# A change to a kernel

A Trainium2 kernel in raw Bass. Each change is traced through the code before it is run; then its result is given, and at the end why.

## The inputs

The reference program's inputs, by name, type and shape:

~~~text
L0_attn_x: float32 [8, 1024, 256]
L0_attn_Wq: float32 [256, 256]
L0_attn_bq: float32 [256]
L0_attn_Wk: float32 [256, 256]
L0_attn_bk: float32 [256]
L0_attn_Wv: float32 [256, 256]
L0_attn_bv: float32 [256]
L0_attn_Wo: float32 [256, 256]
L0_attn_bo: float32 [256]
L0_ffn_wqkv: float32 [2, 256, 1536]
L0_ffn_q_scale: float32 [2, 64]
L0_ffn_k_scale: float32 [2, 64]
L0_ffn_wo: float32 [2, 512, 256]
L0_ffn_ln_g: float32 [2, 256]
L0_ffn_ln_b: float32 [2, 256]
L0_ffn_w1: float32 [2, 256, 1364]
L0_ffn_b1: float32 [2, 1364]
L0_ffn_w2: float32 [2, 682, 256]
L0_ffn_b2: float32 [2, 256]
L0_c: float32 [8, 256]
L0_wmod: float32 [256, 1536]
~~~

## The kernel

This version passes the check below. Parts that the changes do not touch are left out, as marked.

~~~python
from contextlib import ExitStack
from functools import partial
import numpy as np
import concourse.bass as bass
from concourse import mybir
F32 = mybir.dt.float32
BF16 = mybir.dt.bfloat16
I32 = mybir.dt.int32
ALU = mybir.AluOpType
ACT = mybir.ActivationFunctionType
AX = mybir.AxisListType
P = 128
D = 256
KC = D // P
STREAMS = 2
AH, AD = 16, 16
AG = P // AD
QUARTERS = 4
AV = AD + 1
DEPTH, LH, LD = 2, 8, 64
INNER = LH * LD
PAIRS = LH // 2
LV = LD + 1
HID = 682
HC = -(-HID // P)
LAST = HID - (HC - 1) * P
WINDOW = 128
MASKED = -1e30
EPS_LN, EPS_DEN = 1e-5, 1e-6
MAGIC = float(0x5F3759DF)
FILLS_A = [("z", 0), ("qk", 1), ("v", 2), ("phi", 3),
# ... lines 32 to 38 stand in the diff
    for key, bank in [(("A", k), b) for k, b in FILLS_A] + [((l, k), b) for l in range(DEPTH) for k, b in FILLS_L]:
        turn[key] = (bank, count[bank])
        count[bank] += 1
    return turn, count
TURN, FILLS = bank_turns()
STEPS_A = ["norm_a", "turn_z_a", "project_a", "turn_phi", "scores", "numerators", "turn_o_a", "out_a", "modulate"]
ATTEND_BESIDE_FFN = [
    (0, "turn_k"), (0, "turn_q"), (1, "norm"), (0, "sim0"), (0, "sim1"), (1, "turn_z"), (0, "exp0"), (0, "exp1"),
    (1, "widen0"), (0, "turn_p0"), (0, "sim2"), (0, "exp2"), (0, "turn_p1"), (0, "weigh0"), (1, "widen1"),
    (0, "sim3"), (0, "exp3"), (0, "turn_p2"), (0, "weigh1"), (1, "gelu0"), (1, "widen2"), (1, "gelu1"), (1, "gelu2"),
    (0, "turn_p3"), (0, "weigh2"), (1, "narrow"), (0, "weigh3"), (1, "turn_x"), (1, "project_k"), (0, "turn_o"),
    (1, "project_q"), (0, "project_o"), (1, "rotate_q"), (1, "project_v")]
TO_ATTENTION = ("turn_x", "project_k", "project_q", "project_v")
TO_LINEAR = {"widen1": "norm_a", "turn_x": "turn_z_a", "project_k": "project_a"}
ATTEND_BESIDE_LINEAR = [
    (0, "turn_x"), (1, "norm_a"), (0, "project_k"), (0, "project_q"), (0, "rotate_q"), (1, "turn_z_a"),
    (0, "project_v"), (1, "project_a"), (0, "turn_k"), (0, "turn_q"), (0, "sim0"), (0, "exp0"), (1, "turn_phi"),
    (0, "sim1"), (0, "exp1"), (0, "turn_p0"), (0, "sim2"), (0, "exp2"), (1, "scores"), (0, "turn_p1"), (0, "weigh0"),
# ... lines 57 to 63 left out
def issue_order():
    order = [(s, step, 0) for s, step in ATTEND_BESIDE_LINEAR]
# ... lines 66 to 83 left out
def adaln_block(nc, x, waT, woaT, ba, bo, wqkv, qs, ks, wo, ln_g, ln_b, w1, b1, w2, b2, cT, wmod,
                rotary, ident, causal, blockdiag, window, out):
    B = cT.shape[1]
    STREAM_TILES = out.shape[1]
    ROUNDS = B // STREAMS
    TILES = STREAM_TILES // ROUNDS
    mod_dram = nc.dram_tensor("mod_rows", (B + STREAMS, 6 * D), F32, kind="Internal").ap()
    with ExitStack() as ctx:
        def sb(name, shape, dt=F32):
            return ctx.enter_context(nc.sbuf_tensor(name, shape, dt))
        def sem(name):
            return ctx.enter_context(nc.semaphore(name))
        def each(make, name, *a):
            return [make(f"{name}_{s}", *a) for s in range(STREAMS)]
        WA = sb("WA", [P, KC, 3 * D])
        WOA = sb("WOA", [P, KC, D])
        WQKV = sb("WQKV", [P, DEPTH, KC, 3 * INNER])
        WO = sb("WO", [P, DEPTH, INNER // P, D])
        W1 = sb("W1", [P, DEPTH, KC, 2 * HID])
# ... lines 103 to 106 left out
        B1 = sb("B1", [P, DEPTH * 2 * HC])
        LN = sb("LN", [P, 2 * DEPTH * KC])
        ROT = sb("ROT", [P, DEPTH, TILES, 2, 2, LD])
        IDENT = sb("IDENT", [P, P])
        IDENTB = sb("IDENTB", [P, P], BF16)
# ... lines 112 to 118 stand in the diff
        mod = each(sb, "mod", [P, 4 * D])
        modT = each(sb, "modT", [P, 2 * KC])
# ... lines 121 to 129 stand in the diff
        KCOL, QCOL, LNCOL = (0, 3 * LH + 2), (LH, 2 * LH + 2), (2 * LH + 1, 2 * LH)
# ... lines 131 to 143 stand in the diff
            assert at + n <= SCRATCH
            names = " ".join("abcd"[:len(shape)])
            sizes = dict(zip("bcd", shape[1:]))
            return [t[:, at:at + n].rearrange(f"p ({names}) -> p {names}", **sizes) for t in scratch]
        qkb = carve(0, 2 * AH, AD)
        ex = carve(512, 2 * AH, AD)
        below = carve(1024, 2 * AH, AD)
        spreadq = carve(0, KC, AG, P)
        t0 = carve(0, AH * AV)
        branch = carve(512, D)
# ... lines 154 to 166 stand in the diff
        oT = carve(2560, INNER // P, P)
        gl = carve(0, HC, P)
        hid = carve(768, HC, P)
        xb = carve(1536, D)
        bank = [[ctx.enter_context(nc.psum_tensor(f"bank_{s}_{b}", [P, 512], F32)) for b in range(4)]
                for s in range(STREAMS)]
        filled = [[sem(f"filled_{s}_{b}") for b in range(4)] for s in range(STREAMS)]
        drained = [[sem(f"drained_{s}_{b}") for b in range(4)] for s in range(STREAMS)]
        modulation_loaded, weights_loaded, rotary_loaded = sem("modulation_loaded"), sem("weights_loaded"), sem("rotary_loaded")
        silu_ready, gate_step, modrow_full, modrow_ready, mod_stored = (
            sem("silu_ready"), sem("gate_step"), sem("modrow_full"), sem("modrow_ready"), sem("mod_stored"))
        consts_ready, factors_ready = sem("consts_ready"), sem("factors_ready")
        xin_loaded, mod_loaded, tails_zeroed, state_zeroed = (
            each(sem, "xin_loaded"), each(sem, "mod_loaded"), each(sem, "tails_zeroed"), each(sem, "state_zeroed"))
        spread_by_scalar, spread_by_vector = each(sem, "spread_by_scalar"), each(sem, "spread_by_vector")
        chain = sem("vector_chain")
        z_ready = each(sem, "z_ready")
        exp_ready, below_ready, phi_ready, state_ready, x1_ready, xl_ready, y_ready, y_stored = (
            each(sem, "exp_ready"), each(sem, "below_ready"), each(sem, "phi_ready"), each(sem, "state_ready"),
            each(sem, "x1_ready"), each(sem, "xl_ready"), each(sem, "y_ready"), each(sem, "y_stored"))
        squares_ready = each(sem, "squares_ready")
# ... lines 188 to 198 stand in the diff
            b, turn = TURN[key]
            eng.wait_ge(drained[s][b], n[s] * FILLS[b] + (turn + AHEAD))
        def wait_filled(eng, s, n, key):
            b, turn = TURN[key]
            eng.wait_ge(filled[s][b], n[s] * FILLS[b] + (turn + 1))
        def wait_drained(eng, s, n, key):
            b, turn = TURN[key]
            eng.wait_ge(drained[s][b], n[s] * FILLS[b] + (turn + 1 + AHEAD))
        def fill(s, key):
            return filled[s][TURN[key][0]]
# ... lines 209 to 224 stand in the diff
            return eng.snap(reg, min_val=0, max_val=most)
        def run_passes(eng, one_pass, begin_batch=None):
            def place(j, i, last):
                n = j * TILES + i
                ns = [own(eng, n, STREAM_TILES - 1) for s in range(STREAMS)]
                iis = [i if last else own(eng, i, TILES - 1) for s in range(STREAMS)]
                return ORDER, ns, iis, [own(eng, n + 1, STREAM_TILES), ns[1]], [j + 1 if last else j, j], last
            one_pass(FIRST, [0, 0], [0, 0], [0, 0], [0, 0], True)
            with eng.Fori(0, ROUNDS) as j:
                if begin_batch:
                    begin_batch(j)
                with eng.Fori(0, TILES - 1) as i:
                    one_pass(*place(j, i, False))
                one_pass(*place(j, TILES - 1, True))
        def issue(order, steps):
            for s, step, l in order:
                if step in steps:
                    steps[step](s, l)
        block = ctx.enter_context(nc.Block())
        @block.sync
        def _(sp):
            count = [0]
            def load(dst, src):
                sp.dma_start(dst, src).then_inc(weights_loaded, 16)
                count[0] += 1
            sp.dma_start(crow.rearrange("p (c b) -> p c b", c=KC), cT.rearrange("(c p) b -> p c b", p=P)).then_inc(modulation_loaded, 16)
# ... lines 251 to 279 left out
            sp.dma_start(mod_dram[B:B + STREAMS], modrow[0:STREAMS]).then_inc(mod_stored, 16)
            def one_pass(order, n, i, na, ja, next_batch):
                def prefetch(s, l):
                    sp.wait_ge(x1_ready[s], na[s] + 1)
                    sp.dma_start(xin[s][:], x[s, bass.ds(na[s] + 1, 1)].rearrange("o p d -> (o p) d")).then_inc(xin_loaded[s], 16)
                def last_token(s, l):
                    if l == 0:
                        sp.wait_ge(tails_zeroed[s], ja[1] + 1)
                        sp.wait_ge(tail_saved[s], ja[1] * (TILES * 16 * DEPTH) + (i[s] * (16 * DEPTH) + AHEAD))
# ... lines 289 to 292 left out
                def shift_tokens(s, l):
# ... lines 294 to 296 left out
                    sp.dma_start(tailrow[s][:, l], xl[s][P - 1:P, P:D]).then_inc(tail_saved[s], 16)
                def store(s, l):
                    if l == DEPTH - 1:
                        sp.wait_ge(y_ready[s], n[s] + (1 + AHEAD))
                        sp.dma_start(out[s, bass.ds(n[s], 1)].rearrange("o p d -> (o p) d"), y[s][:]).then_inc(y_stored[s], 16)
                issue(order, {"out_a": prefetch, "turn_q": last_token, "project_o": shift_tokens, "narrow": store})
            run_passes(sp, one_pass)
            for s in range(STREAMS):
                sp.wait_ge(y_stored[s], 16 * STREAM_TILES + AHEAD)
                sp.wait_ge(xin_loaded[s], 16 * (STREAM_TILES + (2 if s == 0 else 1)))
                sp.wait_ge(tail_saved[s], 16 * DEPTH * STREAM_TILES + AHEAD)
        @block.tensor
        def _(pe):
            def project(s, n, key, lhsT, rhs, cols, rows=P):
                wait_free(pe, s, n, key)
                for c in range(len(lhsT)):
                    mm = nc.tensor.matmul(held(s, key)[0:rows, 0:cols], lhsT[c], rhs[c],
                                          start=(c == 0), stop=(c == len(lhsT) - 1))
                mm.then_inc(fill(s, key), 1)
            def turn(s, n, key, blocks):
                wait_free(pe, s, n, key)
                for k, b in enumerate(blocks):
                    mm = nc.tensor.transpose(held(s, key)[:, k * P:(k + 1) * P], b, IDENT[:])
                mm.then_inc(fill(s, key), 1)
# ... lines 321 to 324 left out
            for k in range(3):
                for c in range(KC):
                    mm = nc.tensor.matmul(bank[0][k][0:B, :], srow[:, c * B:(c + 1) * B], WM[c][:, k * 512:(k + 1) * 512],
                                          start=(c == 0), stop=(c == KC - 1))
                mm.then_inc(modrow_full, 1)
            pe.wait_ge(weights_loaded, 16 * WEIGHT_LOADS)
            pe.wait_ge(consts_ready, NCONST)
            pe.wait_ge(modrow_ready, 6)
            def one_pass(order, n, i, na, ja, next_batch):
# ... lines 334 to 344 left out
                def a_scores(s, l):
                    wait_drained(pe, s, na, ("A", "phi"))
                    for m in range(QUARTERS):
# ... lines 348 to 353 left out
                        nc.tensor.matmul(held(s, key)[:], phiT[s][:, 1, c], spreadq[s][:, c, g:g + AG // 2].rearrange("p g t -> p (g t)"),
                                         start=True, stop=True).then_inc(fill(s, key), 1)
                def a_numerators(s, l):
                    key = ("A", "num")
                    wait_free(pe, s, na, key)
                    pe.wait_ge(state_ready[s], na[s] + AHEAD)
# ... lines 360 to 366 left out
                    for h in range(AH):
                        if h % (AH // QUARTERS) == 0:
                            wait_drained(pe, s, na, ("A", f"score{h // (AH // QUARTERS)}"))
                        mm = nc.tensor.matmul(acc[:, h * AV:(h + 1) * AV], sm[s][:, h], v1[s][:, h],
                                              start=False, stop=(h == AH - 1), skip_group_check=True)
                    mm.then_inc(fill(s, key), 1)
                    key = ("A", "kv")
                    wait_free(pe, s, na, key)
                    for c in range(KC):
                        mm = nc.tensor.matmul(held(s, key)[:, c * w:(c + 1) * w], phi[s][:, 1, c * P:(c + 1) * P],
                                              v1[s][:, c * AG:(c + 1) * AG].rearrange("p h d -> p (h d)"), start=True, stop=True)
                    mm.then_inc(fill(s, key), 1)
# ... lines 379 to 382 left out
                def a_out(s, l):
                    wait_drained(pe, s, na, ("A", "o"))
                    project(s, na, ("A", "wo"), [oaT[s][:, c] for c in range(KC)], [WOA[:, c] for c in range(KC)], D)
# ... lines 386 to 391 left out
                def project_qkv(key, s, l):
                    wait_drained(pe, s, n, (l, "x"))
                    xs = [zT[s][:, c, 0:P] for c in range(KC)]
                    k = "qkv".index(key)
                    project(s, n, (l, key), xs, [WQKV[:, l, c, k * INNER:(k + 1) * INNER] for c in range(KC)], INNER)
                def turn_q(s, l):
                    pe.wait_ge(q_ready[s], n[s] * DEPTH + (l + 1))
                    turn(s, n, (l, "qT"), [qk[s][:, 0, p] for p in range(PAIRS)])
# ... lines 400 to 419 stand in the diff
                def weigh_v(p, s, l):
                    key = (l, f"o{p // 2}")
# ... lines 422 to 434 stand in the diff
                    wait_drained(pe, s, n, (l, "o1"))
                    turn(s, n, (l, "o"), [on[s][:, c] for c in range(INNER // P)])
                def project_o(s, l):
                    wait_drained(pe, s, n, (l, "o"))
                    project(s, n, (l, "wo"), [oT[s][:, c] for c in range(INNER // P)], [WO[:, l, c] for c in range(INNER // P)], D)
                def turn_z(s, l):
                    pe.wait_ge(z_ready[s], n[s] * 3 + (2 + l))
                    turn(s, n, (l, "z"), halves(z[s]))
                def widen(m, s, l):
# ... lines 444 to 446 left out
                    for k in range(2):
                        rows = LAST if 2 * m + k == HC - 1 else P
                        for g in range(2):
                            at = g * HID + (2 * m + k) * P
                            for c in range(KC):
                                mm = nc.tensor.matmul(held(s, key)[0:rows, (2 * k + g) * P:(2 * k + g + 1) * P],
                                                      W1[:, l, c, at:at + rows], zT[s][:, c, 0:P],
                                                      start=(c == 0), stop=(c == KC - 1))
                    mm.then_inc(fill(s, key), 1)
                def narrow(s, l):
                    key = (l, "w2")
                    wait_free(pe, s, n, key)
                    for m in range(HC):
                        if m % 2 == 0:
                            wait_drained(pe, s, n, (l, f"ag{m // 2}"))
                        rows = LAST if m == HC - 1 else P
                        mm = nc.tensor.matmul(held(s, key)[:, 0:D], hid[s][0:rows, m], W2[0:rows, l, m],
                                              start=(m == 0), stop=(m == HC - 1))
                    mm.then_inc(fill(s, key), 1)
                steps = {"turn_z_a": a_turn_z, "project_a": a_project, "turn_phi": a_turn_phi, "scores": a_scores,
                         "numerators": a_numerators, "turn_o_a": a_turn_o, "out_a": a_out,
                         "turn_x": turn_x, "turn_q": turn_q, "turn_k": turn_k, "turn_o": turn_o,
# ... lines 469 to 475 stand in the diff
        @block.scalar
        def _(act):
            act.wait_ge(modulation_loaded, 48)
            nc.scalar.activation(srow, crow, ACT.Silu).then_inc(silu_ready, 1)
            act.wait_ge(weights_loaded, 16 * WEIGHT_LOADS)
            act.wait_ge(consts_ready, NCONST)
            act.wait_ge(mod_stored, 32)
            def copy(dst, src):
                return nc.scalar.activation(dst, src, ACT.Copy)
            def load_modulation(s, j):
                act.wait_ge(y_ready[s], j * TILES + AHEAD)
                row = mod_dram[bass.ds(j * STREAMS + s, 1)]
                act.dma_start(mod[s][:], row[:, 2 * D:].partition_broadcast(P).rearrange("p o d -> p (o d)")).then_inc(mod_loaded[s], 16)
                with nc.allow_non_contiguous_dma(reason="two rows of 256 for each batch element, one to a partition"):
# ... lines 490 to 494 left out
            def one_pass(order, n, i, na, ja, next_batch):
                def affine_z(s, n, key, scale, bias):
                    wait_filled(act, s, n, key)
                    for c in range(KC):
                        ins = nc.scalar.activation(zT[s][:, c, 0:P], held(s, key)[:, c * P:(c + 1) * P], ACT.Identity,
                                                   scale=scale[c], bias=bias[c])
                    ins.then_inc(drain(s, key), 1)
# ... lines 502 to 510 left out
                def a_phiT(s, l):
                    key = ("A", "phi")
                    wait_filled(act, s, na, key)
                    copy(phiT[s].rearrange("p q c t -> p (q c t)"), held(s, key)[:]).then_inc(drain(s, key), 1)
                    wait_drained(act, s, na, key)
                    for g in range(0, AG, 2):
                        ins = nc.scalar.activation(spreadq[s][:, :, g], phiT[s][:, 0], ACT.Copy, scale=BLOCKDIAG[:, g * AV:g * AV + 1])
                        if g % (AG // 2) == AG // 2 - 2:
                            ins.then_inc(spread_by_scalar[s], 1)
                def a_oT(s, l):
                    wait_filled(act, s, na, ("A", "o"))
                    copy(oaT[s].rearrange("p c t -> p (c t)"), held(s, ("A", "o"))[:, 0:D]).then_inc(drain(s, ("A", "o")), 1)
                def shift_x(s, l):
                    key = (l, "x")
                    wait_filled(act, s, n, key)
                    copy(zT[s][:, 1, 0:1], tailcol[s][:, l:l + 1]).then_inc(tail_used[s], 1)
                    copy(zT[s][:, 0, 0:P], held(s, key)[:, 0:P])
                    copy(zT[s][:, 1, 1:P + 1], held(s, key)[:, P:2 * P])
                    act.wait_ge(tail_used[s], n[s] * DEPTH + (l + 1))
                    copy(tailcol[s][:, l:l + 1], held(s, key)[:, 2 * P - 1:2 * P]).then_inc(drain(s, key), 1)
                def squares(q, s, l):
                    key = (l, "qk"[q])
                    wait_filled(act, s, n, key)
                    nc.scalar.activation(sq[s][:, q].rearrange("p h d -> p (h d)"), held(s, key)[:],
# ... lines 535 to 557 stand in the diff
                    ins.then_inc(drain(s, key), 1)
                def turned_p(p, s, l):
                    key = (l, f"p{p}")
                    wait_filled(act, s, n, key)
                    copy(pT[s][:, p % 2].rearrange("p a t -> p (a t)"), held(s, key)[:]).then_inc(drain(s, key), 1)
                def affine(s, l):
                    g = (l * 2) * KC
                    affine_z(s, n, (l, "z"), [LN[:, g + c:g + c + 1] for c in range(KC)],
                             [LN[:, g + KC + c:g + KC + c + 1] for c in range(KC)])
                def gelus(pair, s, l):
                    for m in (2 * pair, 2 * pair + 1):
                        key = (l, f"ag{m // 2}")
                        if m % 2 == 0:
                            wait_filled(act, s, n, key)
                        rows = LAST if m == HC - 1 else P
                        b = (l * 2 + 1) * HC + m
                        at = (2 * (m % 2) + 1) * P
                        nc.scalar.activation(gl[s][0:rows, m], held(s, key)[0:rows, at:at + P], ACT.Gelu,
# ... lines 576 to 583 stand in the diff
                issue(order, steps)
            run_passes(act, one_pass, begin_batch)
        @block.vector
        def _(dve):
            V = nc.vector
            V.memset(ZERO[:], 0.0).then_inc(consts_ready, 1)
# ... lines 590 to 599 stand in the diff
                dst = modrow[:, k * D:(k + 1) * D]
                if k in (0, 3):
                    V.tensor_copy(dst, src).then_inc(modrow_ready, 1)
                elif k in (1, 4):
                    V.tensor_scalar(dst, src, 1.0, None, ALU.add).then_inc(modrow_ready, 1)
                else:
# ... lines 606 to 608 left out
                    V.tensor_scalar(modtmp[:, 0:D], src, 0.0, 2.0, ALU.is_ge, ALU.mult).then_inc(gate_step, 1)
                    V.tensor_scalar(modtmp[:, D:2 * D], src, -1.0, 0.25, ALU.mult, ALU.max).then_inc(gate_step, 1)
                    dve.wait_ge(gate_step, before + 2)
                    V.tensor_tensor(modtmp[:, D:2 * D], src, modtmp[:, D:2 * D], ALU.max).then_inc(gate_step, 1)
                    dve.wait_ge(gate_step, before + 3)
                    V.scalar_tensor_tensor(out=dst, in0=modtmp[:, 0:D], scalar=-1.0, in1=modtmp[:, D:2 * D],
                                           op0=ALU.add, op1=ALU.mult).then_inc(modrow_ready, 1)
# ... lines 616 to 626 stand in the diff
                V.memset(state[1][:], 0.0).then_inc(state_zeroed[1], 1)
                for s in range(STREAMS):
                    dve.wait_ge(tail_saved[s], j * (16 * DEPTH * TILES) + AHEAD)
                    V.memset(tailcol[s][:], 0.0)
                    V.memset(tailrow[s][:], 0.0).then_inc(tails_zeroed[s], 1)
            def one_pass(order, n, i, na, ja, next_batch):
                links = [0 if order is FIRST else CHAIN_FIRST]
                def link(ins):
                    links[0] += 1
                    ins.then_inc(chain, 1)
                    dve.wait_ge(chain, n[0] * CHAIN + links[0])
                def first_guess(cols):
                    v, r = (RS[:, a, cols] for a in range(2))
                    link(V.tensor_scalar(r.bitcast(I32), v.bitcast(I32), -0.5, MAGIC, ALU.mult, ALU.add))
                def rsqrt(cols, ready=None):
                    first_guess(cols)
                    v, r, t = (RS[:, a, cols] for a in range(3))
                    for k in range(3):
                        link(V.tensor_tensor(t, r, r, ALU.mult))
                        link(V.scalar_tensor_tensor(out=t, in0=t, scalar=-0.5, in1=v, op0=ALU.mult, op1=ALU.mult))
                        ins = V.scalar_tensor_tensor(out=r, in0=t, scalar=1.5, in1=r, op0=ALU.add, op1=ALU.mult)
                        if ready and k == 2:
                            ins.then_inc(ready, 1)
                        else:
                            link(ins)
                def variance(s, parts, between=None):
                    for k, part in enumerate(parts):
                        if k == 1:
                            between()
                        ins = V.bn_stats(st[s][:, k], part)
# ... lines 657 to 660 left out
                def scaled(s, parts):
                    at = 0
                    for part in parts:
                        w = part.shape[1]
                        ins = V.tensor_scalar(z[s][:, at:at + w], part, mv[s][:, 0:1], RS[:, 1, LNCOL[s]:LNCOL[s] + 1],
# ... lines 666 to 682 left out
                def a_bias(s, l):
                    wait_filled(dve, s, na, ("A", "qk"))
                    V.tensor_tensor(qkb[s].rearrange("p h d -> p (h d)"), held(s, ("A", "qk"))[:], BA[:, 0:2 * D],
                                    ALU.add).then_inc(drain(s, ("A", "qk")), 1)
# ... lines 687 to 689 left out
                    V.tensor_tensor(v1[s][:, :, 0:AD], held(s, ("A", "v"))[:, 0:D].rearrange("p (h d) -> p h d", h=AH),
                                    BA[:, 2 * D:].rearrange("p (h d) -> p h d", h=AH), ALU.add).then_inc(drain(s, ("A", "v")), 1)
                def a_phi(s, l):
                    dve.wait_ge(exp_ready[s], na[s] + 1)
                    V.scalar_tensor_tensor(out=phi[s].rearrange("p q (h d) -> p (q h) d", d=AD), in0=qkb[s][:], scalar=0.0,
                                           in1=ex[s][:], op0=ALU.max, op1=ALU.add).then_inc(phi_ready[s], 1)
                def a_spread(s, l):
                    wait_drained(dve, s, na, ("A", "phi"))
                    for g in range(1, AG, 2):
                        ins = V.tensor_scalar(spreadq[s][:, :, g], phiT[s][:, 0], BLOCKDIAG[:, g * AV:g * AV + 1], None, ALU.mult)
                        if g % (AG // 2) == AG // 2 - 1:
                            ins.then_inc(spread_by_vector[s], 1)
                def a_mask(s, l):
                    for m in range(QUARTERS):
# ... lines 704 to 706 left out
                        V.tensor_tensor(sm[s][:, m * per:(m + 1) * per], held(s, key)[:].rearrange("p (h t) -> p h t", h=per),
                                        CAUSAL[:].unsqueeze(1).to_broadcast((P, per, P)), ALU.mult).then_inc(drain(s, key), 1)
                def a_divide(s, l):
# ... lines 710 to 714 left out
                    V.tensor_tensor(oa[s][:], num[:, :, 0:AD], rd[s][:, 1].unsqueeze(2).to_broadcast((P, AH, AD)),
                                    ALU.mult).then_inc(drain(s, key), 1)
                    key = ("A", "kv")
                    wait_filled(dve, s, na, key)
                    V.tensor_tensor(t0[s][:], held(s, key)[:, 0:AH * AV], BLOCKDIAG[:], ALU.mult).then_inc(drain(s, key), 1)
                    wait_drained(dve, s, na, key)
                    V.tensor_tensor(state[s][:], state[s][:], t0[s][:], ALU.add).then_inc(state_ready[s], 1)
                def a_add(s, l):
# ... lines 723 to 725 left out
                    V.tensor_tensor(branch[s][:, 0:D], held(s, key)[:, 0:D], BO[:], ALU.add).then_inc(drain(s, key), 1)
                    wait_drained(dve, s, na, key)
                    link(V.tensor_tensor(branch[s][:, 0:D], branch[s][:, 0:D], mod[s][:, 0:D], ALU.mult))
                    V.tensor_tensor(x1[s][:], branch[s][:, 0:D], xin[s][:], ALU.add).then_inc(x1_ready[s], 1)
                def modulate(s, l):
# ... lines 731 to 733 left out
                    V.tensor_tensor(xl[s][:], z[s][:], mod[s][:, D:2 * D], ALU.add).then_inc(xl_ready[s], 1)
                def rotate(q, s, l):
# ... lines 736 to 741 left out
                    V.tensor_tensor(rot2[s][:, q].rearrange("p h (b d) -> p h b d", b=2),
                                    got.rearrange("p (h b d) -> p h b d", h=LH, b=2)[:, :, ::-1],
                                    factor[1].rearrange("p o (b d) -> p o b d", b=2).to_broadcast((P, LH, 2, LD // 2)),
                                    ALU.mult).then_inc(drain(s, key), 1)
                    if q == 0:
                        wait_drained(dve, s, n, key)
                        V.tensor_tensor(qk[s][:, 0].rearrange("p a t -> p (a t)"), rot1[s][:, 0].rearrange("p h d -> p (h d)"),
                                        rot2[s][:, 0].rearrange("p h d -> p (h d)"), ALU.add).then_inc(q_ready[s], 1)
                    else:
                        key_norms(s)
                def square_sums(q, s):
                    at = (QCOL, KCOL)[q][s]
                    cols = slice(at, at + LH)
                    link(V.tensor_reduce(RS[:, 0, cols], sq[s][:, q], AX.X, ALU.add))
                    link(V.tensor_scalar(RS[:, 0, cols], RS[:, 0, cols], 1e-24, None, ALU.max))
# ... lines 757 to 759 left out
                def query_scale(s):
                    cols = slice(QCOL[s], QCOL[s] + LH)
                    link(V.tensor_scalar(RS[:, 3, cols], RS[:, 1, cols], 8.0, None, ALU.mult))
                def query_norms(s, l):
                    cols = square_sums(0, s)
                    if (s, l) == (0, 0):
                        rsqrt(cols)
                        query_scale(s)
# ... lines 768 to 778 stand in the diff
                    V.tensor_copy(pT[s][:, p % 2].rearrange("p a t -> p (a t)"), held(s, key)[:]).then_inc(drain(s, key), 1)
                def divide(half, s, l):
                    key = (l, f"o{half}")
                    wait_filled(dve, s, n, key)
                    o = held(s, key)[:, 0:4 * LV].rearrange("p (h d) -> p h d", h=4)
                    link(V.reciprocal(rd[s][:, 0, 0:4].unsqueeze(2), o[:, :, LD:LV]))
                    V.tensor_tensor(on[s].rearrange("p c t -> p (c t)")[:, half * 4 * LD:(half + 1) * 4 * LD].rearrange("p (h d) -> p h d", h=4),
                                    o[:, :, 0:LD], rd[s][:, 0, 0:4].unsqueeze(2).to_broadcast((P, 4, LD)),
                                    ALU.mult).then_inc(drain(s, key), 1)
                def add_attention(s, l):
                    wait_filled(dve, s, n, (l, "wo"))
                    V.tensor_tensor(xl[s][:], xl[s][:], held(s, (l, "wo"))[:, 0:D], ALU.add).then_inc(drain(s, (l, "wo")), 1)
# ... lines 791 to 805 left out
                def gates(m, s, l):
                    key = (l, f"ag{m}")
                    dve.wait_ge(gelu_ready[s], n[s] * (HC * DEPTH) + (l * HC + 2 * m + 2))
                    for k in (2 * m, 2 * m + 1):
                        rows = LAST if k == HC - 1 else P
                        b = (l * 2) * HC + k
                        at = 2 * (k % 2) * P
                        ins = V.scalar_tensor_tensor(out=hid[s][0:rows, k], in0=held(s, key)[0:rows, at:at + P],
                                                     scalar=B1[0:rows, b:b + 1], in1=gl[s][0:rows, k],
                                                     op0=ALU.add, op1=ALU.mult)
                    ins.then_inc(drain(s, key), 1)
                def add_ffn(s, l):
                    wait_filled(dve, s, n, (l, "w2"))
                    dve.wait_ge(xb_ready[s], n[s] * DEPTH + (l + 1))
                    dve.wait_ge(tail_saved[s], n[s] * (16 * DEPTH) + (16 * (l + 1) + AHEAD))
                    V.tensor_tensor(xl[s][:], xb[s][:], held(s, (l, "w2"))[:, 0:D], ALU.add).then_inc(drain(s, (l, "w2")), 1)
                    if l == DEPTH - 1:
                        finish(s)
                def finish(s):
                    wait_drained(dve, s, n, (DEPTH - 1, "w2"))
                    dve.wait_ge(y_stored[s], n[s] * 16 + AHEAD)
                    link(V.tensor_tensor(y[s][:], xl[s][:], mod[s][:, 3 * D:], ALU.mult))
                    V.tensor_tensor(y[s][:], y[s][:], x1[s][:], ALU.add).then_inc(y_ready[s], 1)
# ... lines 829 to 831 left out
                steps = {"norm_a": a_norm, "project_a": project_a, "turn_phi": a_spread, "scores": a_mask, "numerators": a_divide,
# ... lines 833 to 843 left out
        def _(pool):
            G = nc.gpsimd
            pool.wait_ge(consts_ready, NCONST)
            pool.wait_ge(rotary_loaded, 16 * DEPTH)
            pool.wait_ge(weights_loaded, 16 * WEIGHT_LOADS)
            for l in range(DEPTH):
                for q in range(2):
                    for f in range(2):
# ... lines 852 to 855 left out
                        G.tensor_tensor(fac, fac, sc.unsqueeze(1).to_broadcast((P, TILES, 2, LD // 2)), ALU.mult).then_inc(factors_ready, 1)
            def one_pass(order, n, i, na, ja, next_batch):
                def rotate_k(s, l):
                    wait_drained(pool, s, n, (l, "k"))
                    k = qk[s][:, 1].rearrange("p a t -> p (a t)")
                    G.tensor_tensor(k, rot1[s][:, 1].rearrange("p h d -> p (h d)"), rot2[s][:, 1].rearrange("p h d -> p (h d)"),
                                    ALU.add).then_inc(ksum_ready[s], 1)
                    pool.wait_ge(ksum_ready[s], n[s] * DEPTH + (l + 1))
# ... lines 864 to 878 stand in the diff
    from concourse.bass_utils import run_bass_kernel_spmd
    def of(name):
        return np.ascontiguousarray(inputs[name])
    x = of("L0_attn_x")
    B, N, _ = x.shape
    R, T = B // STREAMS, N // P
    xt = x.reshape(R, STREAMS, T, P, D).transpose(1, 0, 2, 3, 4).reshape(STREAMS, R * T, P, D)
    xt = np.concatenate([xt, np.zeros((STREAMS, 2, P, D), x.dtype)], axis=1)
    f4 = np.float32
    half = np.arange(0, LD, 2, dtype=f4)
    inv_freq = (f4(1.0) / np.power(f4(10000.0), half / f4(LD))).astype(f4)
    t = np.arange(N, dtype=f4)
    freqs = (t[:, None] * inv_freq[None, :]).astype(f4).astype(np.float64)
    base = ((half + f4(0.4 * LD)) / f4(1.4 * LD)).astype(np.float64)
    power = (t.astype(np.float64) - N // 2) / float(WINDOW // 2)
    scale = base[None, :] ** power[:, None]
    cos, sin = np.cos(freqs), np.sin(freqs)
    rot = np.empty((N, 2, 2, LD), f4)
    for q, sc in enumerate((scale, 1.0 / scale)):
        rot[:, q, 0] = np.concatenate([cos * sc, cos * sc], axis=1)
        rot[:, q, 1] = np.concatenate([-sin * sc, sin * sc], axis=1)
    rot = rot.reshape(T, P, 2 * 2 * LD).transpose(1, 0, 2).reshape(P, T * 4 * LD)
    r = np.arange(P)
    blockdiag = np.zeros((P, KC, AG, AV), f4)
    for g in range(AG):
# ... lines 904 to 913 stand in the diff
    b1[:, :, 0:HID] = of("L0_ffn_b1").reshape(DEPTH, 2, HID)
    arrays = {
        "x": xt,
        "waT": np.concatenate([of(f"L0_attn_W{k}").T for k in "qkv"], axis=1),
        "woaT": of("L0_attn_Wo").T,
        "ba": np.concatenate([of(f"L0_attn_b{k}") for k in "qkv"])[None],
        "bo": of("L0_attn_bo")[None],
        "wqkv": of("L0_ffn_wqkv"), "qs": of("L0_ffn_q_scale"), "ks": of("L0_ffn_k_scale"), "wo": of("L0_ffn_wo"),
        "ln_g": columns(np.stack([of("L0_ffn_ln_g"), of("L0_ffn_ln_b")], axis=1), KC), "ln_b": of("L0_ffn_ln_b"),
        "w1": of("L0_ffn_w1"), "b1": columns(b1, HC), "w2": of("L0_ffn_w2"), "b2": of("L0_ffn_b2").reshape(1, -1),
        "cT": of("L0_c").T, "wmod": of("L0_wmod"),
        "rotary": rot, "ident": np.eye(P, dtype=f4), "causal": (r[:, None] <= r[None, :]).astype(f4),
        "blockdiag": blockdiag.reshape(P, -1), "window": window.reshape(P, -1),
    }
    arrays = {f"in_{k}": np.ascontiguousarray(v) for k, v in arrays.items()}
# ... lines 929 to 934 left out
~~~

## The check

Each version is built for the chip and then run in the instruction-level simulator with its race detector on. The run must end, and the outputs must be finite and agree with the reference within bounds. A version can fail by a data race, a semaphore race, a deadlock, NaN or inf, wrong values, a read of memory that it has not written, or a refusal by the build. The simulator fills memory that was never written with NaN and refuses most reads of bytes that still belong to an earlier tile.

## Change 1, to the kernel above

~~~diff
--- before.py
+++ after.py
@@ -32,7 +32,7 @@
            ("score0", 1), ("score1", 0), ("score2", 3), ("score3", 1), ("num", 2), ("kv", 0),
            ("o", 3), ("wo", 1)]
 FILLS_L = [("x", 1), ("k", 3), ("q", 2), ("v", 0), ("kT", 0), ("qT", 1),
-           ("sim0", 1), ("sim1", 2), ("p0", 0), ("sim2", 1), ("p1", 0), ("sim3", 2), ("p2", 0), ("o0", 3),
+           ("sim0", 2), ("sim1", 3), ("p0", 0), ("sim2", 1), ("sim3", 2), ("p1", 0), ("o0", 3), ("p2", 0),
            ("p3", 0), ("o1", 3), ("o", 0), ("wo", 1), ("z", 2), ("ag0", 3), ("ag1", 0), ("ag2", 1), ("w2", 2)]
 def bank_turns():
     turn, count = {}, [0] * 4
@@ -112,7 +112,7 @@
         CAUSAL = sb("CAUSAL", [P, P])
         ZERO = sb("ZERO", [P, 1])
         BLOCKDIAG = sb("BLOCKDIAG", [P, AH * AV])
-        WINDOWB = sb("WINDOWB", [P, 2, 2 * 2 * WINDOW], BF16)
+        WINDOWB = sb("WINDOWB", [P, 3, 2 * 2 * WINDOW], BF16)
         xin = each(sb, "xin", [P, D])
         x1 = each(sb, "x1", [P, D])
         xl = each(sb, "xl", [P, D])
@@ -121,9 +121,9 @@
         state = each(sb, "state", [P, AH * AV])
         tailcol = each(sb, "tailcol", [P, DEPTH])
         tailrow = each(sb, "tailrow", [1, DEPTH, P])
-        qT = each(sb, "qT", [P, 2, PAIRS, P])
-        kprev = each(sb, "kprev", [P, DEPTH, PAIRS, P])
-        vprev = each(sb, "vprev", [P, DEPTH, LH, LV])
+        qT = each(sb, "qT", [P, PAIRS, P])
+        kring = each(sb, "kring", [P, DEPTH, PAIRS, 2, P])
+        vring = each(sb, "vring", [P, DEPTH, 2, LH, LV])
         st = each(sb, "st", [P, 2, 6])
         mv = each(sb, "mv", [P, 2])
         RS = sb("RS", [P, 4, 4 * LH + 2])
@@ -131,13 +131,12 @@
         z = each(sb, "z", [P, D])
         zT = each(sb, "zT", [P, KC, P + 1])
         v1 = each(sb, "v1", [P, AH, AV])
-        vw = each(sb, "vw", [P, LH, LV])
         mx = each(sb, "mx", [P, 2, LH])
         rd = each(sb, "rd", [P, 2, AH])
         xs2 = each(sb, "xs2", [P, P])
         spare = each(sb, "spare", [P, 1])
         y = each(sb, "y", [P, D])
-        SCRATCH = 5632
+        SCRATCH = 5120
         scratch = each(sb, "scratch", [P, SCRATCH])
         def carve(at, *shape):
             n = int(np.prod(shape))
@@ -154,13 +153,12 @@
         phi = carve(2048, 2, D)
         phiT = carve(2560, 2, KC, P)
         sm = carve(3072, AH, P)
-        oa = carve(5120, AH, AD)
-        oaT = carve(5376, KC, P)
+        oa = carve(1024, AH, AD)
+        oaT = carve(1280, KC, P)
         sq = carve(0, 2, LH, LD)
         rot1 = carve(1024, 2, LH, LD)
         rot2 = carve(2048, 2, LH, LD)
         qk = carve(3072, 2, PAIRS, P)
-        kT = carve(4608, PAIRS, P)
         pr = carve(0, 2, 4, WINDOW)
         pT = carve(1024, 2, 4, P)
         on = carve(2048, INNER // P, P)
@@ -188,11 +186,12 @@
         q_ready, ksum_ready, knorm_ready, k_ready = (
             each(sem, "q_ready"), each(sem, "ksum_ready"), each(sem, "knorm_ready"), each(sem, "k_ready"))
         negmax_ready = each(sem, "negmax_ready")
-        kv_moved = each(sem, "kv_moved")
         tail_read, tail_saved, shifted = each(sem, "tail_read"), each(sem, "tail_saved"), each(sem, "shifted")
         tail_used = each(sem, "tail_used")
         gelu_ready = each(sem, "gelu_ready")
         xb_ready = each(sem, "xb_ready")
+        def heads_of(p):
+            return [4 * (p // 2) + p % 2, 4 * (p // 2) + p % 2 + 2]
         def held(s, key):
             return bank[s][TURN[key][0]]
         def wait_free(eng, s, n, key):
@@ -209,16 +208,16 @@
         def drain(s, key):
             return drained[s][TURN[key][0]]
         AHEAD = 1
-        given_ahead = [*drained[0], *drained[1], *state_ready, *kv_moved, *tail_saved, *y_ready, *y_stored]
+        given_ahead = [*drained[0], *drained[1], *state_ready, *tail_saved, *y_ready, *y_stored]
         WEIGHT_LOADS = 8 + 5 * DEPTH + 5
-        NCONST = 12
+        NCONST = 9
         WM = [ROT[:, l].rearrange("p t q f d -> p (t q f d)")[:, 0:6 * D] for l in range(DEPTH)]
         crow = z[0][:, 0:KC * B]
         srow = z[1][:, 0:KC * B]
         modrow = scratch[0][0:B, 0:6 * D]
         modtmp = scratch[0][0:B, 6 * D:8 * D]
         scales = y[0][:, 0:DEPTH * 2 * LD].rearrange("p (l q d) -> p l q d", l=DEPTH, q=2)
-        windowf = scratch[1][:, 0:2 * 4 * WINDOW]
+        windowf = scratch[1][:, 0:3 * 4 * WINDOW]
         def own(eng, value, most):
             reg = eng.alloc_register(f"own_{nc.next_id()}")
             eng.reg_mov(reg, value)
@@ -400,20 +399,23 @@
                 def turn_k(s, l):
                     pe.wait_ge(k_ready[s], n[s] * DEPTH + (l + 1))
                     turn(s, n, (l, "kT"), [qk[s][:, 1, p] for p in range(PAIRS)])
-                def sim(p, s, l):
-                    if p == 0:
-                        pe.wait_ge(kv_moved[s], n[s] * (2 * DEPTH) + (2 * l + AHEAD))
-                    key = (l, f"sim{p}")
-                    wait_free(pe, s, n, key)
-                    first = (i[s] + (TILES - 1)) // TILES
-                    nc.tensor.matmul(held(s, key)[:], IDENTB[:], WINDOWB[:, bass.ds(first, 1)].rearrange("p o n -> p (o n)"),
-                                     start=True, stop=False, skip_group_check=True)
+                def sims(g, s, l):
+                    if g == 0:
+                        wait_drained(pe, s, n, (l, "qT"))
+                    keys = [(l, f"sim{2 * g + e}") for e in range(2)]
+                    which = (i[s] + (TILES - 1)) // TILES + i[s] % 2
                     for e in range(2):
-                        for kb, keys in enumerate((kprev[s][:, l, p], kT[s][:, p])):
-                            col = (2 * e + kb) * WINDOW
-                            mm = nc.tensor.matmul(held(s, key)[:, col:col + WINDOW], qT[s][:, e, p], keys,
-                                                  start=False, stop=(e == 1 and kb == 1), skip_group_check=True)
-                    mm.then_inc(fill(s, key), 1)
+                        wait_free(pe, s, n, keys[e])
+                        nc.tensor.matmul(held(s, keys[e])[:], IDENTB[:], WINDOWB[:, bass.ds(which, 1)].rearrange("p o n -> p (o n)"),
+                                         start=True, stop=False, skip_group_check=True)
+                    for k in range(2):
+                        for e in range(2):
+                            rows = slice(e * LD, (e + 1) * LD)
+                            mm = nc.tensor.matmul(held(s, keys[e])[:, k * 2 * WINDOW:(k + 1) * 2 * WINDOW], qT[s][rows, 2 * g + k],
+                                                  kring[s][rows, l, 2 * g + k].rearrange("p o t -> p (o t)"),
+                                                  start=False, stop=(k == 1), skip_group_check=True)
+                            if k == 1:
+                                mm.then_inc(fill(s, keys[e]), 1)
                 def turn_p(p, s, l):
                     wait_drained(pe, s, n, (l, f"sim{p}"))
                     turn(s, n, (l, f"p{p}"), [pr[s][:, p % 2, k] for k in range(4)])
@@ -422,13 +424,12 @@
                     if p % 2 == 0:
                         wait_free(pe, s, n, key)
                     wait_drained(pe, s, n, (l, f"p{p}"))
-                    for e in range(2):
-                        h = 2 * p + e
+                    for k, h in enumerate(heads_of(p)):
                         col = (h % 4) * LV
-                        for kb, values in enumerate((vprev[s][:, l, h], vw[s][:, h])):
-                            mm = nc.tensor.matmul(held(s, key)[:, col:col + LV], pT[s][:, p % 2, 2 * e + kb], values,
-                                                  start=(p % 2 == 0 and e == 0 and kb == 0),
-                                                  stop=(p % 2 == 1 and e == 1 and kb == 1), skip_group_check=True)
+                        for kb in range(2):
+                            mm = nc.tensor.matmul(held(s, key)[:, col:col + LV], pT[s][:, p % 2, 2 * k + kb], vring[s][:, l, kb, h],
+                                                  start=(p % 2 == 0 and k == 0 and kb == 0),
+                                                  stop=(p % 2 == 1 and k == 1 and kb == 1), skip_group_check=True)
                     if p % 2 == 1:
                         mm.then_inc(fill(s, key), 1)
                 def turn_o(s, l):
@@ -469,7 +470,8 @@
                          "project_o": project_o, "turn_z": turn_z, "narrow": narrow}
                 steps.update({f"project_{k}": partial(project_qkv, k) for k in "qkv"})
                 for p in range(PAIRS):
-                    steps.update({f"sim{p}": partial(sim, p), f"turn_p{p}": partial(turn_p, p), f"weigh{p}": partial(weigh_v, p)})
+                    steps.update({f"turn_p{p}": partial(turn_p, p), f"weigh{p}": partial(weigh_v, p)})
+                steps.update({"sim0": partial(sims, 0), "sim2": partial(sims, 1)})
                 steps.update({f"widen{m}": partial(widen, m) for m in range(HC // 2)})
                 issue(order, steps)
             run_passes(pe, one_pass)
@@ -535,23 +537,22 @@
                                          ACT.Square).then_inc(squares_ready[s], 1)
                 def keep_v(s, l):
                     wait_filled(act, s, n, (l, "v"))
-                    act.wait_ge(kv_moved[s], n[s] * (2 * DEPTH) + (2 * l + AHEAD))
-                    copy(vw[s][:, :, 0:LD], held(s, (l, "v"))[:].rearrange("p (h d) -> p h d", h=LH)).then_inc(drain(s, (l, "v")), 1)
-                def turned(name, s, l):
-                    dst = {"kT": kT, "o": oT}[name]
-                    wait_filled(act, s, n, (l, name))
-                    copy(dst[s].rearrange("p a t -> p (a t)"), held(s, (l, name))[:]).then_inc(drain(s, (l, name)), 1)
+                    copy(vring[s][:, l, bass.ds(i[s] % 2, 1), :, 0:LD].rearrange("p o h d -> p (o h) d"),
+                         held(s, (l, "v"))[:].rearrange("p (h d) -> p h d", h=LH)).then_inc(drain(s, (l, "v")), 1)
+                def turned_k(s, l):
+                    wait_filled(act, s, n, (l, "kT"))
+                    copy(kring[s][:, l, :, bass.ds(i[s] % 2, 1)].rearrange("p a o t -> p a (o t)"),
+                         held(s, (l, "kT"))[:].rearrange("p (a t) -> p a t", a=PAIRS)).then_inc(drain(s, (l, "kT")), 1)
                 def turned_q(s, l):
                     wait_filled(act, s, n, (l, "qT"))
-                    for e in range(2):
-                        rows = slice(e * LD, (e + 1) * LD)
-                        ins = copy(qT[s][rows, e].rearrange("p a t -> p (a t)"), held(s, (l, "qT"))[rows])
-                    ins.then_inc(drain(s, (l, "qT")), 1)
+                    copy(qT[s].rearrange("p a t -> p (a t)"), held(s, (l, "qT"))[:]).then_inc(drain(s, (l, "qT")), 1)
+                def turned_o(s, l):
+                    wait_filled(act, s, n, (l, "o"))
+                    copy(oT[s].rearrange("p a t -> p (a t)"), held(s, (l, "o"))[:]).then_inc(drain(s, (l, "o")), 1)
                 def probs(p, s, l):
                     key = (l, f"sim{p}")
                     act.wait_ge(negmax_ready[s], n[s] * (PAIRS * DEPTH) + (PAIRS * l + p + 1))
-                    for e in range(2):
-                        h = 2 * p + e
+                    for e, h in enumerate(heads_of(p)):
                         ins = nc.scalar.activation(pr[s][:, p % 2, 2 * e:2 * e + 2].rearrange("p a t -> p (a t)"),
                                                    held(s, key)[:, e * 2 * WINDOW:(e + 1) * 2 * WINDOW], ACT.Exp,
                                                    scale=RS[:, 3, QCOL[s] + h:QCOL[s] + h + 1], bias=mx[s][:, 1, h:h + 1])
@@ -576,8 +577,8 @@
                                              bias=B1[0:rows, b:b + 1]).then_inc(gelu_ready[s], 1)
                 steps = {"turn_z_a": a_h, "project_a": a_exp, "turn_phi": a_phiT, "turn_o_a": a_oT,
                          "turn_x": shift_x, "project_q": partial(squares, 0), "project_k": partial(squares, 1),
-                         "project_v": keep_v, "turn_q": turned_q, "turn_k": partial(turned, "kT"),
-                         "turn_o": partial(turned, "o"), "turn_z": affine}
+                         "project_v": keep_v, "turn_q": turned_q, "turn_k": turned_k,
+                         "turn_o": turned_o, "turn_z": affine}
                 steps.update({f"exp{p}": partial(probs, p) for p in range(PAIRS)})
                 steps.update({f"turn_p{p}": partial(turned_p, p) for p in range(PAIRS // 2)})
                 steps.update({f"gelu{m}": partial(gelus, m) for m in range(HC // 2)})
@@ -590,10 +591,9 @@
             for k, ahead in enumerate(given_ahead):
                 V.memset(RS[:, 0, k:k + 1], 0.0).then_inc(ahead, AHEAD)
             for s in range(STREAMS):
-                V.memset(kprev[s][:], 0.0).then_inc(consts_ready, 1)
-                V.memset(vprev[s][:], 0.0).then_inc(consts_ready, 1)
+                V.memset(kring[s][:], 0.0).then_inc(consts_ready, 1)
+                V.memset(vring[s][:], 1.0).then_inc(consts_ready, 1)
                 V.memset(v1[s][:], 1.0).then_inc(consts_ready, 1)
-                V.memset(vw[s][:], 1.0).then_inc(consts_ready, 1)
             dve.wait_ge(modrow_full, 3)
             for k in range(6):
                 src = bank[0][k // 2][0:B, (k % 2) * D:(k % 2 + 1) * D]
@@ -616,11 +616,7 @@
             dve.wait_ge(weights_loaded, 16 * WEIGHT_LOADS)
             V.tensor_copy(IDENTB[:], IDENT[:]).then_inc(consts_ready, 1)
             V.tensor_copy(WINDOWB[:].rearrange("p f n -> p (f n)"), windowf).then_inc(consts_ready, 1)
-            dve.wait_ge(consts_ready, 11)
             dve.wait_ge(mod_stored, 32)
-            for s in range(STREAMS):
-                ins = V.memset(qT[s][:], 0.0)
-            ins.then_inc(consts_ready, 1)
             dve.wait_ge(factors_ready, 4 * DEPTH)
             dve.wait_ge(consts_ready, NCONST)
             def begin_batch(j):
@@ -768,11 +764,12 @@
                 def rowmax(p, s, l):
                     key = (l, f"sim{p}")
                     wait_filled(dve, s, n, key)
-                    heads = slice(2 * p, 2 * p + 2)
+                    first = heads_of(p)[0]
+                    heads = slice(first, first + 3, 2)
                     link(V.tensor_reduce(mx[s][:, 0, heads], held(s, key)[:].rearrange("p (e t) -> p e t", e=2),
                                             AX.X, ALU.max))
                     V.scalar_tensor_tensor(out=mx[s][:, 1, heads], in0=mx[s][:, 0, heads], scalar=-1.0,
-                                           in1=RS[:, 3, QCOL[s] + 2 * p:QCOL[s] + 2 * p + 2], op0=ALU.mult, op1=ALU.mult).then_inc(negmax_ready[s], 1)
+                                           in1=RS[:, 3, QCOL[s] + first:QCOL[s] + first + 3:2], op0=ALU.mult, op1=ALU.mult).then_inc(negmax_ready[s], 1)
                 def turned_p(p, s, l):
                     key = (l, f"p{p}")
                     wait_filled(dve, s, n, key)
@@ -864,15 +861,10 @@
                     pool.wait_ge(knorm_ready[s], n[s] * DEPTH + (l + 1))
                     k = k.rearrange("p (h d) -> p h d", h=LH)
                     G.tensor_tensor(k, k, RS[:, 1, KCOL[s]:KCOL[s] + LH].unsqueeze(2).to_broadcast((P, LH, LD)), ALU.mult).then_inc(k_ready[s], 1)
-                def move_kv(s, l):
-                    wait_filled(pool, s, n, (l, "o1"))
-                    G.tensor_tensor(kprev[s][:, l], kT[s][:], ZERO[:].unsqueeze(2).to_broadcast((P, PAIRS, P)),
-                                    ALU.add).then_inc(kv_moved[s], 1)
-                    G.tensor_scalar(vprev[s][:, l], vw[s][:], 1.0, 0.0, ALU.mult, ALU.add).then_inc(kv_moved[s], 1)
                 def add_b2(s, l):
                     wait_drained(pool, s, n, (l, "wo"))
                     G.tensor_tensor(xb[s][:], xl[s][:], B2[:, l * D:(l + 1) * D], ALU.add).then_inc(xb_ready[s], 1)
-                issue(order, {"project_k": rotate_k, "weigh3": move_kv, "project_o": add_b2})
+                issue(order, {"project_k": rotate_k, "project_o": add_b2})
             run_passes(pool, one_pass)
 def kernel(**inputs):
     import concourse.bacc as bacc
@@ -904,10 +896,13 @@
         blockdiag[g * AD:(g + 1) * AD, :, g] = 1.0
     prev = np.where(r[None, :] >= r[:, None], 0.0, MASKED)
     this = np.where(r[None, :] <= r[:, None], 0.0, MASKED)
-    window = np.empty((P, 2, 2, 2, WINDOW), f4)
-    window[:, 0, :, 0] = MASKED
-    window[:, 1, :, 0] = prev[:, None, :]
-    window[:, :, :, 1] = this[:, None, None, :]
+    window = np.empty((P, 3, 2, 2, WINDOW), f4)
+    window[:, 0, :, 0] = this[:, None, :]
+    window[:, 0, :, 1] = MASKED
+    window[:, 1, :, 0] = this[:, None, :]
+    window[:, 1, :, 1] = prev[:, None, :]
+    window[:, 2, :, 0] = prev[:, None, :]
+    window[:, 2, :, 1] = this[:, None, :]
     def columns(v, chunks):
         return v.reshape(v.shape[0], v.shape[1], chunks, P).transpose(3, 0, 1, 2).reshape(P, -1)
     b1 = np.zeros((DEPTH, 2, HC * P), f4)
~~~

### Trace

1. Hunks in order.
   - FILLS_L: new banks and turns for sim0..sim3, p1, o0.
   - WINDOWB gains a third pattern.
   - qT is halved; kprev/vprev become kring/vring.
   - vw goes; SCRATCH shrinks to 5120.
   - oa/oaT move to 1024/1280; kT goes.
   - kv_moved goes; heads_of is new; NCONST is 9; windowf widens to 1536.
   - PE: sim becomes sims; weigh_v uses heads_of and vring.
   - ACT: keep_v, turned_k, turned_q, turned_o, probs.
   - DVE: set-up memsets, rowmax strides. Pool: move_kv goes. Host: window has three patterns.

2. Bank turns. In both printed orders PE issues, per stream: turn_k, turn_q, sim0, turn_p0, sim2, turn_p1, weigh0. ATTEND_BESIDE_FFN goes on: sim3, turn_p2, weigh1, turn_p3, weigh2, weigh3, turn_o. The `sim0` step fills sim0 (bank 2) and sim1 (bank 3); the `sim2` step fills sim2 (bank 1) and sim3 (bank 2). Fills per bank:
   - bank 0: v, kT, p0, p1, p2, p3, o, ag1
   - bank 1: x, qT, sim2, wo, ag2
   - bank 2: q, sim0, sim3, z, w2
   - bank 3: k, sim1, o0, o1, ag0

   Each list agrees with issue order. "sim1" and "sim3" have no PE entry, and `if step in steps` skips them.

3. Can `wait_free` lock up? sim0 needs q drained and sim1 needs k drained, both by rotate; k_ready, which turn_k awaits, already lies behind rotate. sim3 needs sim0 drained by exp0, which precedes step sim2 and which turn_p0 also awaits. o0 needs sim1 drained by exp1, earlier on ACT. No cycle appears.

4. Does PE see finished keys? sims waits for `(l, "qT")` drained. turned_k precedes turned_q on ACT, and the Trainium skill (PSUM page) gives ScalarE's queue as strict FIFO, so kring is written before qT's increment. For values, turn_k's wait_free on bank 0 needs v drained, so vring precedes weigh.

5. With kv_moved gone, can a ring slot be overwritten while read? Tile n writes slot i%2. turned_k waits for kT filled, and that PE fill comes after tile n-1's sims; keep_v waits for v filled, after tile n-1's weighs. Matmuls complete in program order by the skill's TensorE page, so both writes follow all old reads. Layers have separate indices.

6. Masks: `which = (i + TILES-1)//TILES + i%2`.
   - i=0 gives 0: slot 0 this, slot 1 MASKED.
   - i=1 gives 2: slot 0 prev, slot 1 this.
   - i=2 gives 1: slot 0 this, slot 1 prev.
   - i=TILES-1 gives 1 or 2 by parity.

   Range 0..2 fits three patterns. A new batch starts at slot 0 and masks slot 1, so stale keys have zero weight; set-up fills kring with 0 and vring with 1. keep_v writes only 0:LD, so the ones column survives.

7. Heads: bank e of group g holds pairs 2g+k, hence heads 4g+2k+e. heads_of(2g+e) is [4g+e, 4g+e+2], the same. For p=3: heads 5 and 7. rowmax uses slice(5, 8, 2), RS the same stride, and weigh columns are (h%4)*LV, filling 0..3 over two p values. pr blocks 2k+kb pair with vring slot kb.

8. Row tiles: e=0 uses rows 0–63 into one bank, e=1 rows 64–127 into another. The skill forbids different row tiles in one bank at once; within one `sims` call each bank gets only one partial row tile, after a full-height window matmul that shares its rows, and on bank 2 sim3's `wait_free` keeps it behind sim0's drain. The window matmul alone has start=True over 512 columns; the 256-column products then accumulate.

9. sim3 is now filled before turn_p1, while exp3 overwrites pr[:, 1], which turn_p1 reads. Is that a race? rowmax3 no longer implies turn_p1 is done. However, ACT's own turned_p(1) runs at step turn_p1 (range(PAIRS // 2) gives 0 and 1), and its `wait_filled` for p1 follows the transposes. exp3 stands after it in the printed FFN order; the tail of the LINEAR order is left out. exp2 is similarly behind turned_p(0). The lost implication is replaced by the ACT wait.

10. oa 1024..1280 and oaT 1280..1536 overlap spreadq (0..2048) and below. a_divide writes oa after num is filled, so PE has finished the scores that read spreadq; below feeds the exponentials, which precede phi and the scores. t0 (0..272) and branch (512..768) miss both. Later rot1 (1024..2048) is written after a k or q fill, behind a_out on PE, so oaT's reads are over. hid (768..1536) of the FFN precedes spreadq's writes in the same bytes, so oa adds no earlier exposure. sm ends at 5120, so the assertion holds.

11. Constants: ZERO 1, three memsets for each of two streams 6, IDENTB 1, WINDOWB 1, total 9. The dropped wait at 11 guarded only qT's memset; DVE still waits for NCONST. windowf is 3*512=1536 words and the host array 3*2*2*128=1536. ACT, PE and Pool await NCONST before scratch[1] is reused. qT is wholly written by turned_q before reading.

12. Operands: vring[:, l, ds, :, 0:LD] is [P,1,8,64], merging to [P,8,64]; kring[:, l, :, ds] is [P,4,1,128], merging to [P,4,128]. Partitions stay in dim 0. `i[s] % 2` lies in 0..1.

13. Space. Taking TILES=8 (WM needs at least 6) and lines 103–106 as W2 and the biases, shared words are 25929. Each stream has 13319, made of scratch 5120, kring 2048, vring 2080, qT 512 and others 3559. Total 25929+26638=52567 words, 210268 bytes, against about 208 KiB=212992. About 2.7 KB remain, less any padding. Lines 103–106 are not printed, so this margin is conditional.

14. Removing move_kv drops Pool's wait on o1. rotate_k keeps its drained-k wait and add_b2 its drained-wo wait; no remaining reader uses kprev, vw or kv_moved. The link count in rowmax is unchanged.

15. Nothing traced fails. The riskiest new access is exp3's write of pr[:, 1] with sim3 filled early; `wait_filled(act, s, n, key)` in turned_p(1) closes it. Residual doubt lies in SBUF space and the omitted order lines. A pass is forecast.

Verdict before the run: it passes the check (chance of passing: 85 in 100).

### Result

The version passed the check.

## Why change 1 passed

A near version was refused by the build:

~~~text
AssertionError: ran out of SBUF while allocating tensor scratch_1 (dt.float32[128, 5632]); need 22528B, have 20704B (base=208640, top=229344)
  line 927, in kernel: adaln_block(nc, *args, out)
  line 140, in adaln_block: scratch = each(sb, "scratch", [P, SCRATCH])
  line 97, in each: return [make(f"{name}_{s}", *a) for s in range(STREAMS)]
  line 93, in sb: return ctx.enter_context(nc.sbuf_tensor(name, shape, dt))
~~~

From that version to this one:

~~~diff
--- before.py
+++ after.py
@@ -137,5 +137,5 @@
         spare = each(sb, "spare", [P, 1])
         y = each(sb, "y", [P, D])
-        SCRATCH = 5632
+        SCRATCH = 5120
         scratch = each(sb, "scratch", [P, SCRATCH])
         def carve(at, *shape):
@@ -154,6 +154,6 @@
         phiT = carve(2560, 2, KC, P)
         sm = carve(3072, AH, P)
-        oa = carve(5120, AH, AD)
-        oaT = carve(5376, KC, P)
+        oa = carve(1024, AH, AD)
+        oaT = carve(1280, KC, P)
         sq = carve(0, 2, LH, LD)
         rot1 = carve(1024, 2, LH, LD)
@@ -404,5 +404,5 @@
                         wait_drained(pe, s, n, (l, "qT"))
                     keys = [(l, f"sim{2 * g + e}") for e in range(2)]
-                    which = 2 * ((i[s] + (TILES - 1)) // TILES) - i[s] % 2
+                    which = (i[s] + (TILES - 1)) // TILES + i[s] % 2
                     for e in range(2):
                         wait_free(pe, s, n, keys[e])
@@ -900,8 +900,8 @@
     window[:, 0, :, 0] = this[:, None, :]
     window[:, 0, :, 1] = MASKED
-    window[:, 1, :, 0] = prev[:, None, :]
-    window[:, 1, :, 1] = this[:, None, :]
-    window[:, 2, :, 0] = this[:, None, :]
-    window[:, 2, :, 1] = prev[:, None, :]
+    window[:, 1, :, 0] = this[:, None, :]
+    window[:, 1, :, 1] = prev[:, None, :]
+    window[:, 2, :, 0] = prev[:, None, :]
+    window[:, 2, :, 1] = this[:, None, :]
     def columns(v, chunks):
         return v.reshape(v.shape[0], v.shape[1], chunks, P).transpose(3, 0, 1, 2).reshape(P, -1)
~~~

The tightest point is SBUF space. The near version kept `SCRATCH = 5632`, which is 22528 B per stream. By the message, `scratch_1` met base 208640 and top 229344, leaving 20704 B, so it was 1824 B short.

This version has `SCRATCH = 5120`, or 20480 B. Two buffers save 4096 B: the base falls to 206592, `scratch_1` ends at 227072, and 2272 B remain. That is arithmetic on the message's numbers.

The shrink is possible because `oa = carve(1024, AH, AD)` and `oaT = carve(1280, KC, P)` leave the top; `sm`, at 3072 with 2048 words, then ends exactly at 5120, so `assert at + n <= SCRATCH` holds. The rule (the allocator must fit every tensor below its top) comes from the message.

The new overlap with `spreadq` (0..2048) is ordered: PE reads `spreadq` in `a_scores` before it fills num, and oa is written only after that; the wait itself is in left-out lines.

The mask edits are equivalent. The near `which` gives 0, 1, 2 for i = 0, 1, 2 and the new one 0, 2, 1, with the two patterns swapped to match, so neither bears on the refusal.

The trace in hindsight. The forecast was right. Step 13 decided it, with step 10 for the moved buffers. Step 1's list of fills with new banks and turns is wrong: it lists sim3 and p1, but sim3 stays third on bank 2 and p1 stays fourth on bank 0 within each layer, and it leaves out wo, ag2, o1 and ag0, whose turns change; no later step rests on it. Recounted: 25929 shared words and 13319 per stream give 52567 words, 210268 B, as stated. The message implies 2272 B spare, against the trace's 2724 before "less any padding". Step 13 rested on a guessed TILES of 8 and left-out lines 103–106. Step 9 relied on the unprinted tail of one order, step 2 on unprinted parts of the order, and step 10 on left-out lines of `a_divide`. The pass settles the doubts about space and issue order for this check; a chip run was not run.

To carry over. When a change adds per-stream buffers near the SBUF limit and moves carved regions to shrink a scratch tensor, add up the bytes with every stream counted, then check the highest remaining carve and who last reads the newly shared bytes.
